# A change to a kernel

A Trainium2 kernel in raw Bass. Each change is traced through the code before it is run; then its result is given, and at the end why.

## The inputs

From the reference program:

~~~python
kernel_name = 'mk_macaron_d2_jaxref_r8_d2c130'
~~~

The reference program's inputs, by name, type and shape:

~~~text
L0_attn_x: float32 [8, 512, 128]
L0_attn_W_in: float32 [400, 128]
L0_attn_conv_w: float32 [384, 4]
L0_attn_conv_b: float32 [384]
L0_attn_A_param: float32 [16]
L0_attn_dt_bias: float32 [16]
L0_attn_W_out: float32 [128, 128]
L0_ffn_w_gate: float32 [8, 128]
L0_ffn_W1: float32 [8, 128, 512]
L0_ffn_b1: float32 [8, 512]
L0_ffn_W2: float32 [8, 512, 128]
L0_ffn_b2: float32 [8, 128]
L1_attn_W_q: float32 [128, 128]
L1_attn_W_k: float32 [128, 128]
L1_attn_W_v: float32 [128, 128]
L1_ffn_wqkv: float32 [2, 128, 1536]
L1_ffn_q_scale: float32 [2, 64]
L1_ffn_k_scale: float32 [2, 64]
L1_ffn_wo: float32 [2, 512, 128]
L1_ffn_ln_g: float32 [2, 128]
L1_ffn_ln_b: float32 [2, 128]
L1_ffn_w1: float32 [2, 128, 682]
L1_ffn_b1: float32 [2, 682]
L1_ffn_w2: float32 [2, 341, 128]
L1_ffn_b2: float32 [2, 128]
~~~

## The kernel

This version passes the check below. Parts that the changes do not touch are left out, as marked.

~~~python
import math
from contextlib import ExitStack
import numpy as np
import concourse.bass as bass
from concourse import mybir
F32 = mybir.dt.float32
F32R = mybir.dt.float32r
BF16 = mybir.dt.bfloat16
ALU = mybir.AluOpType
ACT = mybir.ActivationFunctionType
AX = mybir.AxisListType
P = 128
# ... lines 13 to 20 left out
WIN = 64
# ... lines 22 to 25 left out
HID = 341
MC = 3
MW = 114
# ... lines 29 to 45 left out
SS_SCALE = 65536.0
# ... lines 47 to 51 left out
START = 1
# ... lines 53 to 57 left out
    def sem(self, name):
        self.sems.append(self.nc.alloc_semaphore(name=name))
        return self.sems[-1]
# ... lines 61 to 77 left out
def split_weights(dve, pairs, sem, count):
    for raw, hi, lo in pairs:
# ... lines 80 to 82 left out
        dve.tensor_tensor(lo, raw, hi, ALU.subtract).then_inc(sem, 1)
        count += 1
    return count
def load_phase(nc, m, w, x_in, consts, x_sorted):
    with Phase(nc) as c:
# ... lines 88 to 104 left out
        def _(sp):
# ... lines 106 to 109 left out
            sp.dma_start(m.before[:], consts["before"]).then_inc(rest_in, 16)
# ... lines 111 to 188 left out
class Norm:
    def __init__(self, nc, c, m, name, cb, vb, shift=False, switch=False):
# ... lines 191 to 193 left out
        sem = lambda n: c.sem(f"{name}_{n}")
        self.taken, self.centred, self.squared = sem("taken"), sem("centred"), sem("squared")
        self.varied, self.logged, self.scaled, self.normed = sem("varied"), sem("logged"), sem("scaled"), sem("normed")
# ... lines 197 to 201 left out
    def take(self, eng, n, src, b, after=None):
        eng.wait_ge(self.centred, START + n)
        if self.shift:
            eng.tensor_copy(self.xs[:P // 2, :], src[:P // 2, bass.ds(b * T, T)]).then_inc(self.taken, 1)
            eng.tensor_copy(self.xs[P // 2:, 1:], src[P // 2:, bass.ds(b * T, T - 1)]).then_inc(self.taken, 1)
        else:
            eng.tensor_copy(self.xs[:], seq(src, b)).then_inc(self.taken, 1)
    def centre(self, pe, n, src=None):
        if src is None:
            pe.wait_ge(self.taken, START + (n + 1) * (1 + self.shift))
        pe.wait_ge(self.normed, START + n)
        pe.matmul(self.m.ps[:, self.cb, :], self.m.center[:], self.xs[:] if src is None else src, start=True,
                  stop=True).then_inc(self.centred, 1)
    def square(self, act, n):
        act.wait_ge(self.centred, START + n + 1)
        act.wait_ge(self.varied, START + n)
        act.activation(self.sq[:], self.m.ps[:, self.cb, :], ACT.Square).then_inc(self.squared, 1)
    def variance(self, pe, n):
        pe.wait_ge(self.squared, START + n + 1)
        pe.wait_ge(self.logged, START + n)
        pe.matmul(self.m.ps[:, self.vb, :], self.m.mean_of[:], self.sq[:], start=True, stop=True).then_inc(self.varied, 1)
    def scale(self, act, n):
        if self.switch:
            act.preload_act_table_set(EXP_LN)
        act.wait_ge(self.varied, START + n + 1)
        act.wait_ge(self.normed, START + n)
        act.activation(self.rstd[:], self.m.ps[:, self.vb, :], ACT.Ln, bias=self.m.eps[:, 0:1]).then_inc(self.logged, 1)
        act.wait_ge(self.logged, START + n + 1)
        act.activation(self.rstd[:], self.rstd[:], ACT.Exp, scale=-0.5).then_inc(self.scaled, 1)
    def norm(self, dve, n, out=None):
        dve.wait_ge(self.scaled, START + n + 1)
        dve.tensor_tensor(self.out[:] if out is None else out, self.m.ps[:, self.cb, :], self.rstd[:],
                          ALU.mult).then_inc(self.normed, 1)
# ... lines 235 to 238 left out
def dispatch_phase(nc, m, app, w, route, x_sorted, y_sorted):
    WAYS = 2
    LB, XB, PB = 4, [5, 6], 7
    with Phase(nc) as c:
        name = f"moe{app}d"
        sb = lambda n, s, d=F32: c.enter_context(nc.sbuf_tensor(f"{name}_{n}", s, d))
        sem = lambda n: c.sem(f"{name}_{n}")
# ... lines 246 to 263 left out
        def _(pe):
            def tokens(n):
                pe.wait_ge(lns[n % WAYS].normed, START + n // WAYS + 1)
# ... lines 267 to 312 left out
        def _(dve):
# ... lines 314 to 319 left out
            def gates(n):
# ... lines 321 to 323 left out
                dve.tensor_tensor(gate[:], l3, peak[:].unsqueeze(2).to_broadcast([P, TT, NE]),
                                  ALU.subtract).then_inc(peeled, 1)
# ... lines 326 to 420 left out
def experts_phase(nc, m, app, w, route, x_sorted, y_sorted):
# ... lines 422 to 424 left out
    with Phase(nc) as c:
        name = f"moe{app}e"
        sb = lambda n, s, d=F32: c.enter_context(nc.sbuf_tensor(f"{name}_{n}", s, d))
        sem = lambda n: c.sem(f"{name}_{n}")
# ... lines 429 to 433 left out
        x_turned, xh_done, split, up_done, biased = (sem(n) for n in ("x_turned", "xh_done", "split", "up_done", "biased"))
        y_copied = sem("y_copied")
        scattered, gathered = c.zero_sem(f"{name}_scattered"), c.zero_sem(f"{name}_gathered")
        gelued, g_turned, gh_done, gl_done, down_done, y_done = (
            sem(n) for n in ("gelued", "g_turned", "gh_done", "gl_done", "down_done", "y_done"))
# ... lines 439 to 442 left out
        def _(pe):
            def turn_x(i, k):
                pe.wait_ge(x_in[k % 2], START + 16 * GROUP * (i + k // 2 + 1))
                pe.wait_ge(split, START + 2 * i + k)
# ... lines 447 to 449 left out
            def up(i, q, e):
                if q % GROUP == 0:
                    pe.wait_ge(split, START + 2 * i + q // GROUP + 1)
                pe.wait_ge(biased, START + ROUND * i + q - 1)
                cols = bass.ds(e * T, T)
                flat = lambda t: t[:].rearrange("p e t -> p (e t)")[:, cols]
                k, t = q // GROUP, q % GROUP
                mm3(pe, m.ps[:, UB[q % 2], :], (xh[:, k, t, :], xl[:, k, t, :]),
                    (flat(w.w1h), flat(w.w1l))).then_inc(up_done, 1)
            def turn_g(i, q):
                pe.wait_ge(gelued, START + ROUND * i + q + 1)
# ... lines 461 to 497 left out
        def _(act):
# ... lines 499 to 501 left out
            def gelu(i, q):
                act.wait_ge(biased, START + ROUND * i + q + 1)
                act.wait_ge(g_turned, START + ROUND * i + q - 1)
                act.activation(g[:, q % 2, :, :].rearrange("p k d -> p (k d)"), pre[:, q % 2, :], ACT.Gelu).then_inc(gelued, 1)
            def upper(i, q):
                act.wait_ge(g_turned, START + ROUND * i + q + 1)
                act.wait_ge(down_done, START + ROUND * i + q - 1)
                act.activation(gh[:, q % 2, :, :].rearrange("p k d -> p (k d)"), m.ps[:, GB[q % 2], :],
                               ACT.Copy).then_inc(gh_done, 1)
# ... lines 511 to 527 left out
        def _(dve):
            def keep_x(i, k):
                dve.wait_ge(xh_done, START + 2 * i + k + 1)
                dve.tensor_tensor(xl[:, k % 2, :, :].rearrange("p t d -> p (t d)"), m.ps[:, XB, :],
                                  xh[:, k % 2, :, :].rearrange("p t d -> p (t d)"), ALU.subtract).then_inc(split, 1)
            def bias(i, q, e):
                dve.wait_ge(up_done, START + ROUND * i + q + 1)
                dve.wait_ge(gelued, START + ROUND * i + q - 1)
                dve.tensor_tensor(pre[:, q % 2, :], m.ps[:, UB[q % 2], :], w.b1[:, bass.ds(e * T, T)], ALU.add).then_inc(biased, 1)
            def lower(i, q):
                dve.wait_ge(gh_done, START + ROUND * i + q + 1)
                dve.tensor_tensor(gl[:, q % 2, :, :].rearrange("p k d -> p (k d)"), m.ps[:, GB[q % 2], :],
                                  gh[:, q % 2, :, :].rearrange("p k d -> p (k d)"), ALU.subtract).then_inc(gl_done, 1)
# ... lines 541 to 590 left out
        def _(sp):
# ... lines 592 to 608 left out
            for n in range(NTILE // GROUP):
                at = rows_of(n - 1, 1) if n else None
                ahead = rows_of(n + 2, 1)
# ... lines 612 to 622 left out
def combine_phase(nc, m, app, route, y_sorted):
    with Phase(nc) as c:
        name = f"moe{app}c"
        sb = lambda n, s: c.enter_context(nc.sbuf_tensor(f"{name}_{n}", s, F32))
        sem = lambda n: c.sem(f"{name}_{n}")
# ... lines 628 to 640 left out
        def _(dve):
# ... lines 642 to 645 left out
            for n in range(NB):
# ... lines 647 to 650 left out
                for t in range(TT):
                    dve.tensor_scalar(acc[:, n % 2, t, :], route.yg[:, n, 0, t, :], route.share[:, n, 0, t:t + 1], None,
                                      ALU.mult).then_inc(first_done, 1)
# ... lines 654 to 674 left out
        route.index, route.share = sb("index", [P, NB, TOP, TT], mybir.dt.uint32), sb("share", [P, NB, TOP, TT])
# ... lines 676 to 688 left out
def ssm_phase(nc, m, ins):
    with Phase(nc) as c:
        sb = lambda n, s, d=F32: c.enter_context(nc.sbuf_tensor(f"ssm_{n}", s, d))
        sem = lambda n: c.sem(f"ssm_{n}")
# ... lines 693 to 739 left out
        def _(pe):
# ... lines 741 to 751 left out
            for b in range(NB):
                if b + 1 < NB:
                    ln.centre(pe, b + 1, m.x[:, (b + 1) * T:(b + 2) * T])
                if b == NB - 1:
                    pe.wait_ge(ln.normed, START + NB)
# ... lines 757 to 787 left out
        def _(act):
            def softplus(i):
                act.wait_ge(absd, START + 2 - i)
                act.activation(ez[:, i, :], az[:, i, :], ACT.Exp, scale=-1.0).then_inc(exped, 1)
                act.wait_ge(exped, START + 2 - i)
                act.activation(lz[:, i, :], ez[:, i, :], ACT.Ln, bias=1.0).then_inc(logged, 1)
            def decays(i):
                act.wait_ge(cum_done, START + 2 - i)
                act.activation(fall[:, i, :], cum[:, i, :], ACT.Exp, scale=-1.0).then_inc(curves, 1)
# ... lines 797 to 813 left out
        def _(dve):
# ... lines 815 to 829 left out
            def decay(i):
# ... lines 831 to 833 left out
                dve.tensor_tensor_scan(cum[:, i, :], chunk_mask[:], z[:, i, :], 0.0, ALU.mult, ALU.add).then_inc(cum_done, 1)
# ... lines 835 to 838 left out
            def head_states(p):
                s = p % 2
                dve.wait_ge(xrep, START + p + 1)
                dve.tensor_tensor(d1[:, s, :], m.ps[:, XB[s], :], be[:], ALU.mult).then_inc(d1_done, 1)
# ... lines 843 to 846 left out
                dve.tensor_tensor(cg[:, s, :], g[:, s, :], ce[:], ALU.mult).then_inc(cg_done, 1)
# ... lines 848 to 881 left out
            for b in range(NB + 1):
                if b < NB:
# ... lines 884 to 886 left out
                    dve.tensor_tensor(yb[:, b % 2, :], m.ps[:, b % 2, :], y[:], ALU.mult).then_inc(yb_done, 1)
# ... lines 888 to 917 left out
def gated_weights(nc, c, m, ins):
# ... lines 919 to 922 left out
    for l in range(2):
# ... lines 924 to 928 left out
        w.bias, w.b2 = sb(f"w1_bias{l}", [P, 2 * MC]), sb(f"b2_{l}", [P, 1])
        w.tables = sb(f"tables{l}", [P, TT, 4, DH])
        ws.append(w)
    with Phase(nc) as s:
# ... lines 933 to 935 left out
        scales, lnw, b1 = tb("qk_scales", [P, 2, 4, DH]), tb("ln_w", [P, 2, 2]), tb("b1_raw", [P, 2, 2 * MC])
# ... lines 937 to 961 left out
        def _(dve):
            n = 0
            dve.memset(m.ps[:, 0:2, :2 * MC], 0.0).then_inc(cleared, 1)
# ... lines 965 to 969 left out
            for l, w in enumerate(ws):
# ... lines 971 to 976 left out
                dve.tensor_tensor(w.tables[:], w.tables[:], scales[:, l, :, :].unsqueeze(1).to_broadcast([P, TT, 4, DH]),
                                  ALU.mult).then_inc(steps, 1)
                n += 1
                dve.wait_ge(biased, l + 1)
                dve.tensor_tensor(w.bias[:], m.ps[:, l, :2 * MC], b1[:, l, :], ALU.add).then_inc(steps, 1)
                dve.tensor_scalar(raw1, raw1, lnw[:, l, 0:1], None, ALU.mult).then_inc(steps, 1)
# ... lines 983 to 988 left out
        def _(pe):
            pe.wait_ge(rest_in, REST)
            pe.wait_ge(cleared, 1)
            for l in range(2):
                pe.wait_ge(raw_in[l], 32)
                for i in range(2 * MC):
                    lo = (i // MC) * HID + (i % MC) * MW
                    n = min(MW, HID - (i % MC) * MW)
# ... lines 997 to 999 left out
def macaron_phase(nc, m, app, ws):
    A, K, S, O, V, F, G = 0, 1, 2, 4, 5, 6, 7
    NT = T // P
    NI = 2 * NB
    NU = NI * NT
    H2 = 2
    width = [MW, MW, HID - 2 * MW]
    PV_BASE = START + NT
    live = lambda k: not isinstance(k, int) or 0 <= k < NU
    there = lambda j: not isinstance(j, int) or 0 <= j < NI
    with Phase(nc) as c:
        name = f"mac{app}"
        sb = lambda n, s, d=F32: c.enter_context(nc.sbuf_tensor(f"{name}_{n}", s, d))
        sem = lambda n: c.sem(f"{name}_{n}")
        hs = sb("hs", [P, T])
        hh, hl = sb("hh", [P, T], F32R), sb("hl", [P, T], F32R)
# ... lines 1016 to 1020 left out
        v, v_even = sb("v", [P, NT, NHD, DH]), sb("v_even", [P, NT, NHD, DH])
        probs, nmax = sb("probs", [P, H2, HP, P]), sb("nmax", [P, H2, HP])
        psum, prec = sb("psum", [P, H2, HP]), sb("prec", [P, H2, HP])
        pts, ot = sb("pts", [P, H2, T]), sb("ot", [P, HP, P])
        fs, fq, fr, fn = sb("fs", [P, T]), sb("fq", [P, T]), sb("fr", [P, T]), sb("fn", [P, T])
        fh, fl = sb("fh", [P, T], F32R), sb("fl", [P, T], F32R)
        gate, prod = sb("gate", [P, MC, T]), sb("prod", [P, MC, T])
        zeroed, blanked = sem("zeroed"), sem("blanked")
        taken, hi_done, split = sem("taken"), sem("hi_done"), sem("split")
        qk_projected, v_projected = sem("qk_projected"), sem("v_projected")
        rotated, squared, added = sem("rotated"), sem("squared"), sem("added")
        ss_done, ss_logged, rn_done, clipped, normed = sem("ss_done"), sem("ss_logged"), sem("rn_done"), sem("clipped"), sem("normed")
        q_turned, k_turned, qt_kept, kt_kept = sem("q_turned"), sem("k_turned"), sem("qt_kept"), sem("kt_kept")
        sim_done, maxed = sem("sim_done"), [sem(f"maxed{r}") for r in range(H2)]
        exped, recip = [sem(f"exped{r}") for r in range(H2)], sem("recip")
        shared = [sem(f"shared{r}") for r in range(H2)]
        pt_done, pt_kept = [sem(f"pt_done{r}") for r in range(H2)], [sem(f"pt_kept{r}") for r in range(H2)]
# ... lines 1038 to 1044 stand in the diff
        V_MOVES = [16 if t == 0 else 32 for t in range(NT)]
        layer = lambda j, lay: j // NB if isinstance(j, int) else lay
        start_of = lambda j, lay: (j - NB * layer(j, lay)) * T
        @block.tensor
        def _(pe):
            def project(k, j, t, lay, which):
                if not live(k):
                    return
                w = ws[layer(j, lay)]
                cols = slice(t * P, (t + 1) * P)
# ... lines 1055 to 1065 stand in the diff
                if live(k - 2):
                    pe.wait_ge((qt_kept, kt_kept)[which], START + k - 1)
                mm3(pe, m.ps[:, A + which, :], x, (w.h[:, which, :], w.l[:, which, :])).then_inc(qk_projected, 1)
            def turn_qk(k, t):
                if not live(k):
                    return
                if live(k + 1):
                    pe.wait_ge(rotated, START + k + 2)
                pe.wait_ge(normed, START + k + 1)
                for which, kept, done in ((1, kt_kept, k_turned), (0, qt_kept, q_turned)):
                    if not live(k + 1):
                        pe.wait_ge(kept, START + k)
                    for p in range(HP):
                        tr = pe.transpose(m.ps[:, A + which, p * P:(p + 1) * P], qkn[:, t % 2, which, p * P:(p + 1) * P], m.ident[:])
                    tr.then_inc(done, 1)
            def sims(n, t):
                if not live(n):
                    return
                for r in range(H2):
                    if live(n - 1):
# ... lines 1086 to 1091 left out
                for p in range(HP):
                    for k in range(2):
                        for r in range(H2):
                            rows = slice(DH * r, DH * r + DH)
# ... lines 1096 to 1100 left out
            def turn_probs(n, r):
                if not live(n):
                    return
                pe.wait_ge(shared[r], START + n + 1)
                for p in range(HP):
                    tr = pe.transpose(m.ps[:, S + r, p * P:(p + 1) * P], probs[:, r, p, :], m.ident[:])
                tr.then_inc(pt_done[r], 1)
            def values(k, j, t):
                if not live(k):
# ... lines 1110 to 1113 left out
                for r in range(H2):
                    pe.wait_ge(pt_kept[r], START + k + 1)
                for p in range(HP):
                    for half in range(2):
                        for r in range(H2):
                            cols = slice(p * P + half * WIN, p * P + (half + 1) * WIN)
                            mm = pe.matmul(m.ps[r * DH:(r + 1) * DH, O, cols], (v_even, v)[half][:, t, H2 * p + r, :],
                                           pts[:, r, cols], start=True, stop=True)
                mm.then_inc(pv_done, 1)
            def output(k, j, lay):
                if not live(k):
                    return
                wo = ws[layer(j, lay)].wo
                pe.wait_ge(ot_kept, START + k + 1)
                for p in range(HP):
                    mm = pe.matmul(m.ps[:, O, :P], wo[:, p, :], ot[:, p, :], start=(p == 0), stop=(p == HP - 1))
                mm.then_inc(y_done, 1)
            def centre(j):
                if not there(j):
                    return
                pe.wait_ge(f_taken, START + 2 * (j + 1))
                pe.wait_ge(gated, START + MC * j)
                pe.matmul(m.ps[:, F, :], m.center[:], fs[:], start=True, stop=True).then_inc(f_centred, 1)
            def variance(j):
# ... lines 1138 to 1144 stand in the diff
                    return
                w = ws[layer(j, lay)]
                pe.wait_ge(f_split, START + j + 1)
                pe.wait_ge(sem_, START + count)
                cols = slice(part * HID + i * MW, part * HID + i * MW + width[i])
                mm3(pe, m.ps[:width[i], bank, :], (w.w1h[:, cols], w.w1l[:, cols]), (fh[:], fl[:])).then_inc(up_done, 1)
            def down(j, lay):
                if not there(j):
# ... lines 1153 to 1158 stand in the diff
            def item(i, lay=None):
                for t in range(NT):
                    n = i * NT + t
                    before = (i, t - 1) if t else (i - 1, NT - 1)
# ... lines 1163 to 1192 stand in the diff
            with pe.Fori(2, NB - 2) as i:
                item(i, 0)
            for i in range(NB - 2, NB + 2):
                item(i)
            with pe.Fori(NB + 2, NI - 2) as i:
                item(i, 1)
# ... lines 1199 to 1201 left out
        def _(act):
            def square(k):
                if not live(k):
                    return
                act.wait_ge(qk_projected, START + 2 * k + 2)
                act.wait_ge(ss_done, START + k)
                act.activation(squares[:], m.ps[:, A:A + 2, :], ACT.Square).then_inc(squared, 1)
            def scale(k):
                if not live(k):
                    return
                act.wait_ge(ss_done, START + k + 1)
                act.wait_ge(clipped, START + k)
                act.activation(rn[:], ss[:], ACT.Ln, bias=m.tiny[:, 0:1], scale=SS_SCALE).then_inc(ss_logged, 1)
                act.wait_ge(ss_logged, START + k + 1)
                act.activation(rn[:], rn[:], ACT.Exp, scale=-0.5, bias=m.unscale[:, 1:2]).then_inc(rn_done, 1)
            def keep_v(k, j, t):
                if not live(k):
                    return
                act.wait_ge(v_projected, START + k + 1)
                if live(k - NT):
                    act.wait_ge(pv_done, PV_BASE + k - NT + 1)
                    last, at = (j, t - 3) if t == 3 else (j - 1, t + 1)
                    act.wait_ge(v_copied[at], START + V_MOVES[at] * (last + 1))
                act.activation(v[:, t, :, :].rearrange("q h d -> q (h d)"), m.ps[:, V, :], ACT.Copy).then_inc(v_kept, 1)
            def keep_kt(k, t):
                if not live(k):
                    return
                act.wait_ge(k_turned, START + k + 1)
                if live(k - 3):
# ... lines 1231 to 1233 left out
            def exps(k, r):
                if not live(k):
# ... lines 1236 to 1242 left out
            def keep_turned(k, r):
                if not live(k):
# ... lines 1245 to 1248 left out
            def f_square(j):
                if not there(j):
                    return
                act.wait_ge(f_centred, START + j + 1)
                act.wait_ge(f_varied, START + j)
                act.activation(fq[:], m.ps[:, F, :], ACT.Square).then_inc(f_squared, 1)
            def f_scale(j):
                if not there(j):
                    return
                act.wait_ge(f_varied, START + j + 1)
                act.wait_ge(f_normed, START + j)
                act.activation(fr[:], m.ps[:, G, :], ACT.Ln, bias=m.eps[:, 0:1]).then_inc(f_logged, 1)
                act.wait_ge(f_logged, START + j + 1)
                act.activation(fr[:], fr[:], ACT.Exp, scale=-0.5).then_inc(f_scaled, 1)
            def gelu(j, lay, i):
                if not there(j):
                    return
                w = ws[layer(j, lay)]
                act.wait_ge(up_done, START + 2 * MC * j + i + 1)
                act.wait_ge(gated, START + MC * j)
                act.activation(gate[:width[i], i, :], m.ps[:width[i], (F, G, V)[i], :], ACT.Gelu,
                               bias=w.bias[:width[i], MC + i:MC + i + 1]).then_inc(gelued, 1)
            def item(i, lay=None):
                for t in range(NT):
# ... lines 1273 to 1296 stand in the diff
            for i in range(-1, 2):
                item(i)
            with act.Fori(2, NB - 2) as i:
                item(i, 0)
            for i in range(NB - 2, NB + 2):
                item(i)
            with act.Fori(NB + 2, NI - 2) as i:
                item(i, 1)
            for i in range(NI - 2, NI + 2):
# ... lines 1306 to 1317 stand in the diff
                w = ws[layer(j, lay)]
                dve.wait_ge(squared, START + k + 1)
                dve.wait_ge(added, START + k)
                for i in range(2):
                    q = m.ps[:, A:A + 2, :].rearrange("q k (h s j) -> q k h s j", s=2, j=DH // 2)
                    table = w.tables[:, t, i::2, :].rearrange("q k (s j) -> q k s j", s=2)
                    turn = dve.tensor_tensor(turned[:, i, :, :].rearrange("q k (h s j) -> q k h s j", s=2, j=DH // 2),
                                             q[:, :, :, ::-1, :] if i else q,
                                             table.unsqueeze(2).to_broadcast([P, 2, NHD, 2, DH // 2]), ALU.mult)
                turn.then_inc(rotated, 1)
            def norms(k):
                if not live(k):
                    return
                dve.wait_ge(squared, START + k + 1)
                dve.wait_ge(ss_logged, START + k)
                dve.tensor_reduce(ss[:], squares[:].rearrange("q k (h d) -> q k h d", d=DH), AX.X, ALU.add).then_inc(ss_done, 1)
            def clip(k):
                if not live(k):
                    return
                dve.wait_ge(rn_done, START + k + 1)
                dve.wait_ge(normed, START + k)
                dve.tensor_scalar(rc[:], rn[:], 1e12, None, ALU.min).then_inc(clipped, 1)
            def keep_qt(k):
                if not live(k):
                    return
                dve.wait_ge(q_turned, START + k + 1)
                dve.wait_ge(sim_done, START + k)
                dve.tensor_copy(qt[:].rearrange("q p k -> q (p k)"), m.ps[:, A, :]).then_inc(qt_kept, 1)
            def maxima(k, r):
                if not live(k):
# ... lines 1348 to 1351 left out
            def reciprocals(k):
                if not live(k):
                    return
                for r in range(H2):
                    dve.wait_ge(exped[r], START + k + 1)
                    dve.wait_ge(shared[r], START + k)
                dve.reciprocal(prec[:], psum[:]).then_inc(recip, 1)
            def keep_out(k):
                if not live(k):
                    return
                dve.wait_ge(pv_done, PV_BASE + k + 1)
                dve.wait_ge(y_done, START + k)
                dve.tensor_copy(ot[:].rearrange("q p k -> q (p k)"), m.ps[:, O, :]).then_inc(ot_kept, 1)
            def add_out(k, j, t, lay):
                if not live(k):
                    return
# ... lines 1368 to 1389 stand in the diff
                w = ws[layer(j, lay)]
                dve.wait_ge(up_done, START + 2 * MC * j + MC + i + 1)
                dve.wait_ge(gelued, START + MC * j + i + 1)
                dve.wait_ge(down_done, START + j)
                dve.scalar_tensor_tensor(out=prod[:width[i], i, :], in0=m.ps[:width[i], (F, G, F)[i], :],
                                         scalar=w.bias[:width[i], i:i + 1], in1=gate[:width[i], i, :],
                                         op0=ALU.add, op1=ALU.mult).then_inc(gated, 1)
            def f_add(j, lay):
                if not there(j):
                    return
                l = layer(j, lay)
                cols = bass.ds(start_of(j, lay), T)
                dve.wait_ge(down_done, START + j + 1)
                dve.scalar_tensor_tensor(out=m.u[:, cols], in0=m.ps[:, G, :], scalar=ws[l].b2[:, 0:1], in1=m.u[:, cols],
                                         op0=ALU.add, op1=ALU.add).then_inc(f_added, 1)
                if l == 1:
                    dve.wait_ge(f_added, START + j + 1)
                    dve.scalar_tensor_tensor(out=m.x[:, cols], in0=m.u[:, cols], scalar=0.5, in1=m.x[:, cols],
                                             op0=ALU.mult, op1=ALU.add).then_inc(x_done, 1)
            def item(i, lay=None):
                for t in range(NT):
                    n = i * NT + t
# ... lines 1412 to 1442 stand in the diff
                item(i)
            with dve.Fori(2, NB - 2) as i:
                item(i, 0)
            for i in range(NB - 2, NB + 2):
                item(i)
            with dve.Fori(NB + 2, NI - 2) as i:
# ... lines 1449 to 1452 left out
        def _(pool):
            def shifted(dst, sem_, j, lay):
                cols = start_of(j, lay)
                pool.tensor_copy(dst[:P // 2, :], m.u[:P // 2, bass.ds(cols, T)]).then_inc(sem_, 1)
                pool.tensor_copy(dst[P // 2:, 1:], m.u[P // 2:, bass.ds(cols, T - 1)]).then_inc(sem_, 1)
            def take(j, lay):
                if not there(j):
                    return
                pool.wait_ge(split, START + 2 * j)
                if layer(j, lay) == 1:
                    pool.wait_ge(f_added, START + j - NB + 1)
                shifted(hs, taken, j, lay)
                pool.wait_ge(taken, START + 2 * (j + 1))
            def await_upper(j, s):
                if not there(j):
                    return
                pool.wait_ge(taken, START + 2 * (j + 1))
                if there(j - 1):
                    pool.wait_ge(v_projected, START + NT * (j - 1) + 2 * (s + 1))
            def upper(j, s):
                if not there(j):
# ... lines 1474 to 1479 stand in the diff
                pool.wait_ge(u_done, START + NT * (j + 1))
                pool.wait_ge(f_centred, START + j)
                shifted(fs, f_taken, j, lay)
                pool.wait_ge(f_taken, START + 2 * (j + 1))
            def add(k):
                if not live(k):
                    return
                pool.wait_ge(rotated, START + k + 1)
                pool.wait_ge(normed, START + k)
                pool.tensor_tensor(sums[:], turned[:, 0, :, :], turned[:, 1, :, :], ALU.add).then_inc(added, 1)
            def norm(k, t):
                if not live(k):
                    return
                pool.wait_ge(clipped, START + k + 1)
                pool.wait_ge(added, START + k + 1)
                if live(k - 2):
                    pool.wait_ge(q_turned, START + k - 1)
                    pool.wait_ge(k_turned, START + k - 1)
                pool.tensor_tensor(qkn[:, t % 2, :, :].rearrange("q k (h d) -> q k h d", d=DH),
                                   sums[:].rearrange("q k (h d) -> q k h d", d=DH),
                                   rc[:].unsqueeze(3).to_broadcast([P, 2, NHD, DH]), ALU.mult).then_inc(normed, 1)
            def share(k, r):
                if not live(k):
                    return
# ... lines 1504 to 1536 stand in the diff
            for i in range(NB - 2, NB + 2):
                item(i)
            with pool.Fori(NB + 2, NI - 2) as i:
                item(i, 1)
            for i in range(NI - 2, NI + 2):
                item(i)
        @block.sync
        def _(sp):
            def even(j, t):
                k = j * NT + t
                sp.wait_ge(v_kept, START + k + 1)
                sp.wait_ge(pv_done, PV_BASE + k - NT + 1)
# ... lines 1549 to 1552 left out
            with sp.Fori(0, NI) as j:
                for t in range(NT):
                    even(j, t)
            for t in range(NT):
                sp.wait_ge(v_copied[t], START + V_MOVES[t] * NI)
def global_phase(nc, m, ins):
    with Phase(nc) as c:
        sb = lambda n, s, d=F32: c.enter_context(nc.sbuf_tensor(f"glob_{n}", s, d))
        sem = lambda n: c.sem(f"glob_{n}")
# ... lines 1562 to 1568 left out
        w_in, steps, hi_done, split, projected = sem("w_in"), sem("steps"), sem("hi_done"), sem("split"), sem("projected")
# ... lines 1570 to 1572 left out
        Q, K, V, SS = 2, 3, 4, 5
# ... lines 1574 to 1577 left out
        def _(pool):
            ln.take(pool, 0, m.x, 0)
            ln.take(pool, 1, m.x, 1)
            with pool.Fori(0, NB) as b:
                ln.take(pool, b + 2, m.x, b + 2)
        @block.tensor
        def _(pe):
            ln.centre(pe, 0)
            ln.variance(pe, 0)
            ln.centre(pe, 1)
            with pe.Fori(0, NB) as b:
                ln.variance(pe, b + 1)
                pe.wait_ge(split, START + b + 1)
# ... lines 1591 to 1602 left out
                ln.centre(pe, b + 2)
        @block.scalar
        def _(act):
            act.preload_act_table_set(EXP_LN)
            ln.square(act, 0)
            ln.scale(act, 0)
            ln.square(act, 1)
            with act.Fori(0, NB) as b:
                ln.scale(act, b + 1)
# ... lines 1612 to 1618 left out
                for i in (1, 0):
# ... lines 1620 to 1622 left out
                    act.activation(rn[:, i, :], m.ps[:, SS + i, :], ACT.Ln, bias=m.tiny[:, 0:1],
                                   scale=SS_SCALE).then_inc(ss_logged, 1)
                    act.wait_ge(ss_logged, START + 2 * b + 2 - i)
                    act.activation(rn[:, i, :], rn[:, i, :], ACT.Exp, scale=-0.5,
                                   bias=m.unscale[:, 1:2]).then_inc(rn_done, 1)
                ln.square(act, b + 2)
        @block.vector
        def _(dve):
            def halves(n):
                dve.wait_ge(projected, START + 3 * n)
                dve.wait_ge(ln.normed, START + n + 1)
                dve.tensor_copy(xh[:], ln.out[:]).then_inc(hi_done, 1)
                dve.wait_ge(hi_done, START + n + 1)
                dve.tensor_tensor(xl[:], ln.out[:], xh[:], ALU.subtract).then_inc(split, 1)
# ... lines 1637 to 1641 left out
            with dve.Fori(0, NB) as b:
                dve.wait_ge(split, START + b + 1)
                ln.norm(dve, b + 1)
                dve.wait_ge(rn_done, START + 2 * b + 1)
                dve.scalar_tensor_tensor(out=kn[:], in0=rn[:, 1, :], scalar=1e12, in1=m.ps[:, K, :], op0=ALU.min,
                                         op1=ALU.mult).then_inc(k_scaled, 1)
# ... lines 1648 to 1654 left out
                dve.scalar_tensor_tensor(out=qn[:], in0=rn[:, 0, :], scalar=1e12, in1=m.ps[:, Q, :], op0=ALU.min,
                                         op1=ALU.mult).then_inc(q_scaled, 1)
                dve.wait_ge(feated, START + b + 1)
                dve.wait_ge(q_scaled, START + b + 1)
                dve.scalar_tensor_tensor(out=seq(m.x, b), in0=qn[:], scalar=feat[:, 0:1], in1=seq(m.x, b),
                                         op0=ALU.mult, op1=ALU.add).then_inc(x_done, 1)
IDENT = np.eye(P, dtype=np.float32)
def constants():
# ... lines 1663 to 1668 left out
    k["before"] = np.tile((e[None, :] < e[:, None]).astype(np.float32), (P, 1, 1))
# ... lines 1670 to 1684 left out
    seen = (key <= q + WIN) & (key >= q)
# ... lines 1686 to 1696 left out
    scale = (base[None, :] ** power[:, None]).astype(f32)
# ... lines 1698 to 1710 left out
        m.eps, m.before = sb("eps", [P, 1]), sb("before", [P, NE, NE])
        m.ps = c.enter_context(nc.psum_tensor("banks", [P, 8, T], F32))
# ... lines 1713 to 1780 left out
~~~

## The check

Each version is built for the chip and then run in the instruction-level simulator with its race detector on. The run must end, and the outputs must be finite and agree with the reference within bounds. A version can fail by a data race, a semaphore race, a deadlock, NaN or inf, wrong values, a read of memory that it has not written, or a refusal by the build. The simulator fills memory that was never written with NaN and refuses most reads of bytes that still belong to an earlier tile. The race detector takes semaphore waits and drains, with what follows from them, as order. Queue order serves between TensorE's matmuls and transposes, except in the row-tile case below; on another engine it does not order a compute instruction's write after an earlier compute instruction's read, whatever the distance. It also counts as data races, when nothing orders them, two engines on one PSUM bank and 32-partition quadrant, reads included; two matmuls from different row tiles of one tiling mode into one bank and quadrant; and two Pool instructions in which different Q7 cores both read or both write the same 16 partitions, the cores being counted from each operand's start partition. A wait on an engine's compute instruction covers its earlier compute instructions. Most reads of SBUF or PSUM bytes last written under another tensor's name are refused, padding included.

## Change 1, to the kernel above

~~~diff
--- before.py
+++ after.py
@@ -1038,7 +1038,7 @@
         pv_done, ot_kept, y_done, u_done, v_kept = sem("pv_done"), sem("ot_kept"), sem("y_done"), sem("u_done"), sem("v_kept")
         v_copied = [sem(f"v_copied{t}") for t in range(NT)]
         f_taken, f_centred, f_squared, f_varied = sem("f_taken"), sem("f_centred"), sem("f_squared"), sem("f_varied")
-        f_logged, f_scaled, f_normed, f_high, f_split = sem("f_logged"), sem("f_scaled"), sem("f_normed"), sem("f_high"), sem("f_split")
+        f_logged, f_scaled, f_normed, f_upped, f_split = sem("f_logged"), sem("f_scaled"), sem("f_normed"), sem("f_upped"), sem("f_split")
         up_done, gelued, gated, down_done, f_added, x_done = (
             sem("up_done"), sem("gelued"), sem("gated"), sem("down_done"), sem("f_added"), sem("x_done"))
         block = c.block()
@@ -1055,11 +1055,11 @@
                 x = hh[:, cols], hl[:, cols]
                 if which == 2:
                     pe.wait_ge(v_kept, START + k)
-                    if t == NT - 1 and there(j - 2):
+                    if t == 2 and there(j - 2):
                         pe.wait_ge(gelued, START + MC * (j - 1))
                     mm3(pe, m.ps[:, V, :], x, (w.h[:, 2, :], w.l[:, 2, :])).then_inc(v_projected, 1)
                     return
-                if which == 0 and t % 2 == 0:
+                if which == 1 and t % 2 == 0:
                     pe.wait_ge(split, START + 2 * j + t // 2 + 1)
                 if isinstance(k, int) and k == 1:
                     pe.wait_ge(rotated, START + 1)
@@ -1138,7 +1138,8 @@
                 if not there(j):
                     return
                 pe.wait_ge(f_squared, START + j + 1)
-                pe.wait_ge(f_added, START + j)
+                if there(j - 1):
+                    pe.wait_ge(gated, START + MC * (j - 1) + 2)
                 pe.matmul(m.ps[:, G, :], m.mean_of[:], fq[:], start=True, stop=True).then_inc(f_varied, 1)
             def up(j, lay, part, i, bank, sem_, count):
                 if not there(j):
@@ -1153,6 +1154,8 @@
                     return
                 w = ws[layer(j, lay)]
                 pe.wait_ge(gated, START + MC * (j + 1))
+                if there(j + 1):
+                    pe.wait_ge(f_logged, START + j + 2)
                 for i in range(MC):
                     mm = pe.matmul(m.ps[:, G, :], w.w2[:width[i], i, :], prod[:width[i], i, :], start=(i == 0), stop=(i == MC - 1))
                 mm.then_inc(down_done, 1)
@@ -1163,30 +1166,30 @@
                     ahead = (i + (t + 3) // NT, (t + 3) % NT)
                     sims(n, t)
                     turn_qk(n + 1, (t + 1) % NT)
+                    if t == 3:
+                        up(i - 1, lay, 0, 0, F, gelued, MC * (i - 1) + 1)
                     values(n - 1, *before)
-                    if t == 2:
-                        centre(i - 1)
-                    project(n + 3, *ahead, lay, 0)
-                    project(n + 3, *ahead, lay, 1)
-                    output(n - 1, before[0], lay)
-                    project(n + 3, *ahead, lay, 2)
-                    if t == 3:
-                        up(i - 1, lay, 1, 0, F, f_normed, i)
-                    turn_probs(n, 0)
-                    if t == 0:
-                        up(i - 2, lay, 0, 1, G, gelued, MC * (i - 2) + 2)
-                    if t == 3:
-                        up(i - 1, lay, 1, 1, G, f_logged, i)
-                    turn_probs(n, 1)
                     if t == 0:
                         up(i - 2, lay, 0, 2, F, gated, MC * (i - 2) + 1)
+                    project(n + 3, *ahead, lay, 1)
                     if t == 1:
+                        centre(i - 1)
+                    if t == 3:
+                        up(i - 1, lay, 0, 1, G, gelued, MC * (i - 1) + 2)
+                    project(n + 3, *ahead, lay, 0)
+                    if t == 2:
                         down(i - 2, lay)
+                    project(n + 3, *ahead, lay, 2)
+                    turn_probs(n, 0)
+                    if t == 1:
+                        variance(i - 1)
+                    turn_probs(n, 1)
                     if t == 2:
-                        variance(i - 1)
-                    if t == 3:
+                        up(i - 1, lay, 1, 0, F, f_normed, i)
+                        up(i - 1, lay, 1, 1, G, f_added, i - 1)
+                    output(n - 1, before[0], lay)
+                    if t == 2:
                         up(i - 1, lay, 1, 2, V, v_kept, min(n + 4, NU) if isinstance(n, int) else n + 4)
-                        up(i - 1, lay, 0, 0, F, gelued, MC * (i - 1) + 1)
             pe.sem_inc(pv_done, PV_BASE - START)
             for i in range(-1, 2):
                 item(i)
@@ -1273,24 +1276,22 @@
                     n = i * NT + t
                     ahead = (i + (t + 3) // NT, (t + 3) % NT)
                     exps(n, 0)
-                    if t == 3 and there(i - 1):
+                    if t == 1:
+                        f_square(i - 1)
+                    scale(n + 2)
+                    square(n + 3)
+                    if t == 2 and there(i - 1):
                         act.preload_act_table_set(GELU)
-                    square(n + 3)
-                    if t == 2:
-                        f_square(i - 1)
-                    keep_v(n + 3, *ahead)
-                    if t == 3:
-                        gelu(i - 1, lay, 0)
                     keep_turned(n, 0)
                     keep_turned(n, 1)
+                    if t == 1:
+                        f_scale(i - 1)
+                    keep_v(n + 3, *ahead)
                     if t == 2:
-                        f_scale(i - 1)
-                    if t == 3:
-                        gelu(i - 1, lay, 1)
-                        gelu(i - 1, lay, 2)
+                        for k in range(MC):
+                            gelu(i - 1, lay, k)
                         if there(i - 1):
                             act.preload_act_table_set(EXP_LN)
-                    scale(n + 3)
                     keep_kt(n + 2, (t + 2) % NT)
                     exps(n + 1, 1)
             act.preload_act_table_set(EXP_LN)
@@ -1306,12 +1307,6 @@
                 item(i)
         @block.vector
         def _(dve):
-            def lower(j, s):
-                if not there(j):
-                    return
-                cols = slice(s * H2 * P, (s + 1) * H2 * P)
-                dve.wait_ge(hi_done, START + 2 * j + s + 1)
-                dve.tensor_tensor(hl[:, cols], hs[:, cols], hh[:, cols], ALU.subtract).then_inc(split, 1)
             def rotate(k, j, t, lay):
                 if not live(k):
                     return
@@ -1368,22 +1363,18 @@
                 cols = bass.ds(start_of(j, lay) + t * P, P)
                 dve.wait_ge(y_done, START + k + 1)
                 dve.tensor_tensor(m.u[:, cols], m.ps[:, O, :P], m.u[:, cols], ALU.add).then_inc(u_done, 1)
+            def f_upper(j):
+                if not there(j):
+                    return
+                dve.wait_ge(f_scaled, START + j + 1)
+                dve.wait_ge(up_done, START + 2 * MC * j)
+                dve.tensor_tensor(fh[:], m.ps[:, F, :], fr[:], ALU.mult).then_inc(f_upped, 1)
             def f_norm(j):
                 if not there(j):
                     return
                 dve.wait_ge(f_scaled, START + j + 1)
+                dve.wait_ge(f_split, START + j)
                 dve.tensor_tensor(fn[:], m.ps[:, F, :], fr[:], ALU.mult).then_inc(f_normed, 1)
-            def f_upper(j):
-                if not there(j):
-                    return
-                dve.wait_ge(f_normed, START + j + 1)
-                dve.wait_ge(up_done, START + 2 * MC * j)
-                dve.tensor_copy(fh[:], fn[:]).then_inc(f_high, 1)
-            def f_lower(j):
-                if not there(j):
-                    return
-                dve.wait_ge(f_high, START + j + 1)
-                dve.tensor_tensor(fl[:], fn[:], fh[:], ALU.subtract).then_inc(f_split, 1)
             def product(j, lay, i):
                 if not there(j):
                     return
@@ -1412,31 +1403,25 @@
                     before = (i, t - 1) if t else (i - 1, NT - 1)
                     ahead = (i + (t + 3) // NT, (t + 3) % NT)
                     maxima(n, 0)
-                    if t == 3:
-                        f_norm(i - 1)
-                    keep_out(n - 1)
-                    if t == 0:
-                        product(i - 2, lay, 0)
-                    if t == 3:
+                    if t == 1:
+                        product(i - 2, lay, 2)
+                    keep_qt(n + 1)
+                    if t == 2:
                         f_upper(i - 1)
                     reciprocals(n)
-                    if t == 1:
+                    norms(n + 2)
+                    if t == 0:
                         product(i - 2, lay, 1)
-                    clip(n + 2)
-                    if t == 0:
-                        lower(i + 1, 0)
-                    if t == 1:
-                        product(i - 2, lay, 2)
                     if t == 2:
-                        lower(i + 1, 1)
+                        f_norm(i - 1)
                         f_add(i - 2, lay)
                     if t == 3:
-                        f_lower(i - 1)
+                        product(i - 1, lay, 0)
+                    keep_out(n - 1)
+                    clip(n + 2)
+                    rotate(n + 3, *ahead, lay)
                     add_out(n - 1, *before, lay)
-                    rotate(n + 3, *ahead, lay)
-                    norms(n + 3)
                     maxima(n + 1, 1)
-                    keep_qt(n + 2)
             dve.memset(v_even[:P // 2, 0, :, :], 0.0).then_inc(zeroed, 1)
             dve.memset(kt[:, :, :WIN], 0.0).then_inc(zeroed, 1)
             for i in range(-1, 2):
@@ -1474,6 +1459,18 @@
                     return
                 cols = slice(s * H2 * P, (s + 1) * H2 * P)
                 pool.tensor_copy(hh[:, cols], hs[:, cols]).then_inc(hi_done, 1)
+            def lower(j, s):
+                if not there(j):
+                    return
+                cols = slice(s * H2 * P, (s + 1) * H2 * P)
+                pool.wait_ge(hi_done, START + 2 * j + s + 1)
+                pool.tensor_tensor(hl[:, cols], hs[:, cols], hh[:, cols], ALU.subtract).then_inc(split, 1)
+            def f_lower(j):
+                if not there(j):
+                    return
+                pool.wait_ge(f_upped, START + j + 1)
+                pool.wait_ge(f_normed, START + j + 1)
+                pool.tensor_tensor(fl[:], fn[:], fh[:], ALU.subtract).then_inc(f_split, 1)
             def f_take(j, lay):
                 if not there(j):
                     return
@@ -1504,33 +1501,46 @@
                 pool.wait_ge(recip, START + k + 1)
                 pool.tensor_tensor(probs[:, r, :, :], probs[:, r, :, :], prec[:, r, :].unsqueeze(2).to_broadcast([P, HP, P]),
                                    ALU.mult).then_inc(shared[r], 1)
+            def settle(n):
+                if live(n):
+                    pool.wait_ge(shared[1], START + n + 1)
+                if live(n + 2):
+                    pool.wait_ge(added, START + n + 3)
             def item(i, lay=None):
                 for t in range(NT):
                     n = i * NT + t
+                    if t == 3:
+                        await_upper(i + 2, 0)
+                    share(n, 0)
+                    share(n, 1)
+                    if t == 2:
+                        f_lower(i - 1)
+                        if there(i + 2):
+                            settle(n)
+                            if there(i - 1):
+                                pool.wait_ge(f_split, START + i)
+                            take(i + 2, lay)
+                    if t == 3:
+                        upper(i + 2, 0)
                     if t < H2:
-                        await_upper(i + 1, t)
-                    share(n, 0)
-                    if t < H2:
-                        upper(i + 1, t)
-                    share(n, 1)
-                    if t == 3 and there(i + 2):
-                        if live(n):
-                            pool.wait_ge(shared[1], START + n + 1)
-                        if live(n + 2):
-                            pool.wait_ge(added, START + n + 3)
-                        take(i + 2, lay)
+                        lower(i + 1, t)
+                    if t == 0:
+                        await_upper(i + 1, 1)
                     norm(n + 2, (t + 2) % NT)
-                    if t == 1 and there(i - 1):
-                        pool.wait_ge(shared[1], START + (min(n + 1, NU) if isinstance(n, int) else n + 1))
-                        if live(n + 2):
-                            pool.wait_ge(normed, START + n + 3)
-                        f_take(i - 1, lay)
+                    if t == 0:
+                        upper(i + 1, 1)
+                        if there(i - 1):
+                            settle(n)
+                            if live(n + 2):
+                                pool.wait_ge(normed, START + n + 3)
+                            if there(i + 1):
+                                pool.wait_ge(hi_done, START + 2 * (i + 2))
+                            f_take(i - 1, lay)
                     add(n + 3)
             pool.memset(hs[P // 2:, 0:1], 0.0).then_inc(blanked, 1)
             pool.memset(fs[P // 2:, 0:1], 0.0).then_inc(blanked, 1)
             pool.wait_ge(blanked, START + 2)
-            take(0, None)
-            for i in range(-1, 2):
+            for i in range(-2, 2):
                 item(i)
             with pool.Fori(2, NB - 2) as i:
                 item(i, 0)
~~~

### Trace

1. Hunks in order.
- `f_high` becomes `f_upped`.
- `project`: the gelu wait moves to tile `t == 2`, and the `split` wait to `which == 1`.
- `variance` (bank G) waits on `gated` MC*(j-1)+2 instead of `f_added`.
- `down` (G) gains `f_logged` j+2.
- The PE item is reordered: banks F, G, V, A, O.
- The ScalarE item is reordered, with `scale(n+2)` and the table loads moved.
- `lower` moves from DVE to Pool (`hl`).
- `f_upper` now multiplies PSUM into `fh`, `f_norm` waits `f_split`, and `f_lower` moves to Pool (`fl`).
- The DVE item is reordered, with `norms(n+2)` and `keep_qt(n+1)`.
- The Pool item is reordered with `settle`, and starts at -2.

2. Bank A. PE item n runs `turn_qk(n+1)`, then projects n+3, which=1 first. `turn_qk(n+1)` waits `rotated` n+3, so rotate(n+2) has read both banks, and rotate waits `squared`. Project n+3 waits `kt_kept` and `qt_kept` START+n+2, so both copies of k=n+1 are out. `keep_qt(n+1)` now sits in DVE item n. It needs turn_qk(n+1) and sims(n), both ahead of the projection on PE. First trips: project(1) has no transpose before it and takes `rotated` START+1. Project(2) at n=-1 follows turn_qk(0), which waits rotated 2. Both `which` values keep their waits, and `split` is taken before the first of the pair.

3. Could the norm chain lock? norms(n+2) waits squared n+3 (ScalarE item n-1) and ss_logged n+2 (scale(n+1), item n-1). scale(n+2) waits ss_done n+3 and clipped n+2. square(n+3) waits ss_done n+3, which norms(n+2) gives in the same item. norms stands behind reciprocals(n), which needs exps(n,0), ahead of scale, and exps(n,1), from item n-1. clip(n+2) follows rn_done n+3. The chain runs forward, and `squares`, `ss`, `rn` and `rc` each keep their reuse wait.

4. Bank G over item i, with j=i-1. At t=1 variance(j) waits `gated` MC*(i-2)+2, so product(i-2,1), the last reader of G, has finished. f_scale's Ln reads G. At t=2 down(i-2) waits `f_logged` START+i, which is that Ln. f_add(i-2) reads G, and up(j,1,1,G) waits `f_added` START+i-1, which is f_add(i-2). Then up(j,0,1,G) waits gelued MC*j+2, and product 1 reads. For j=0 there is no earlier product. For j=NI-1 there is no next variance, so the skipped `f_logged` wait loses nothing.

5. Bank F. centre(j) at t=1 waits gated MC*j, all three products of i-2. f_upper and f_norm read F after f_scaled. up(j,1,0,F) waits f_normed START+i, and f_upper is earlier on DVE, so it is covered. gelu 0, up(0,0), product 0 (t=3), up(0,2) (next t=0, gated MC*j+1) and product 2 follow. `up_done` runs 1,2,3 for part 1 and 4,5,6 for part 0, matching gelu's i+1 and product's MC+i+1.

6. Bank V. At t=2, project V of n+3 precedes up(j,1,2,V), which waits v_kept n+4. The next V projection is in item t=3, whose ahead tile is 2 with j'=i+1. It waits gelued START+MC*i, all gelus of i-1. The condition's `t == 2` fits that shift. At the tail no projection follows: up(NI-1,V) waits v_kept NU, and gelu(NI-2,2) lies behind product 2, whose `gated` centre(NI-1) awaited.

7. SBUF reuse in the feed-forward part. `fh`: f_upper waits up_done 6j. `fl`: f_lower waits f_upped, so the same up_done covers it. `fn`: f_norm waits f_split START+j. `fr`: f_scale waits f_normed START+j, behind both DVE readers. `prod`: product waits down_done START+j. `gate`: gelu waits gated MC*j. `fl` now gets fn minus the rounded product, the same values as before. Pool tensor_tensor has only SBUF operands here, as the Trainium skill's PSUM page demands in its rule that GpSimd cannot touch PSUM.

8. `hh`/`hl`. upper(i+2,0) at t=3 waits v_projected NT*(i+1)+2, done by PE at t=2. upper(i+1,1) at t=0 waits NT*i+4, given by PE in the same item before turn_probs. Projection V is third for each tile, so it covers `which` 1 and 0. lower(j,0) waits hi_done 2j+1, lower(j,1) waits 2j+2, and both precede take(j+1), which waits split 2(j+1). Projection tile 0 of j=i+1 comes at t=1, after lower(i+1,0) at t=0. Tile 2 comes at t=3, after lower(i+1,1) at t=1.

9. Start of Pool. Item -2: at t=2 take(0) runs with only the memsets ahead, awaited by `blanked`. At t=3 upper(0,0) follows. Item -1: lower(0,0), upper(0,1), lower(0,1), add(0), then take(1). settle(-2) waits added START+1, and that add covers the lower before it. Removing the standalone `take(0, None)` is thus made good.

10. Pool core conflict: the copy starting at partition 64 runs on other cores than full-height instructions do, and the Trainium skill's GPSIMD page says consecutive Pool instructions are no barrier between cores. Before take(i+2) the last instruction is f_lower(i-1), awaited by f_split START+i, or share(2,1) at i=0, awaited by settle. Before f_take(i-1) the last is upper(i+1,1), awaited by hi_done START+2(i+2). At i=NI-1 it is norm, awaited by normed n+3.

11. At i=NI, settle(NU) emits nothing, and the old min(n+1, NU) wait is gone. Is share(NU-1,1) unordered with the copy? f_take waits u_done START+NU. add_out(NU-1) waits y_done, output waits ot_kept, keep_out waits pv_done, values waits pt_kept, and that follows turn_probs, which waits `shared[1]` NU. That chain closes it (the body of keep_turned is partly left out). Both kinds of take end by waiting on their own copies.

12. Does f_take at Pool t=0 block its own supply? It needs add_out(n-1) at the end of DVE item n, behind rotate(n+3), clip(n+2) and output(n-1). Those need share(n), added n+3 and normed n+2, all issued earlier on Pool. norm(n+2), which PE needs for turn_qk(n+2), is also ahead of f_take.

13. At t=2 f_lower stands before norm(n+2). It needs f_normed, behind keep_qt(n+1), reciprocals and norms, with f_scale from t=1. None needs Pool's later work. f_square at t=1 needs centre, which needs f_take (t=0) and product 2, early in DVE t=1. up V at PE's end of t=2 feeds the gelus, behind keep_v. No cycle appears.

14. Table sets: at t=2 the exps and scale precede the GELU load, only copies and gelus follow, then EXP_LN returns. f_scale sits at t=1 under EXP_LN.

15. Weighing: no fault remains. The riskiest access is the last f_take beside share(NU-1,1), ordered through `pool.wait_ge(u_done, START + NT * (j + 1))`. Next is variance into G before down, closed by the `gated` and `f_logged` waits. The forecast is a pass.

Verdict before the run: it passes the check (chance of passing: 86 in 100).

### Result

The version passed the check. It also gave the right result on a Trainium2 chip.

## Why change 1 passed

A near version failed with a data race:

~~~text
RaceCondition: Serialization hazard (Pool instruction with Q7 core 4 reading SBUF partitions 64-79 then Pool instruction with Q7 core 0 reading SBUF partitions 64-79): the earlier instruction is Pool instruction #329 and engine Pool is only synchronized with Pool instructions through #328 when the current instruction issues; two Q7 cores both reading, or both writing, the same 16 SBUF partitions at the same time can corrupt data and hang the Pool engine (seen on trn2 hardware). Make the Pool engine wait for the earlier instruction's completion before it issues the current one.
Earlier instruction:
[cut]
~~~

From that version to this one:

~~~diff
--- before.py
+++ after.py
@@ -1518,4 +1518,6 @@
                         if there(i + 2):
                             settle(n)
+                            if there(i - 1):
+                                pool.wait_ge(f_split, START + i)
                             take(i + 2, lay)
                     if t == 3:
~~~

The easiest place to break is Pool's item at `t == 2`. There `f_lower(i - 1)` reads `fn` and `fh` on all 128 partitions from start 0, so core 4 serves 64-79. `take(i + 2, lay)` then reads `m.u[P // 2:, ...]`, whose start partition 64 gives 64-79 to core 0. The Trainium skill's GPSIMD page says consecutive Pool instructions are no barrier between cores. The message adds the deciding rule: two cores reading, or both writing, the same 16 partitions need a wait for completion.

`settle(n)` awaits `shared[1]` and `added`, both raised by instructions before `f_lower`. In this version `pool.wait_ge(f_split, START + i)` awaits `f_lower(i - 1)` itself, whose `f_split` increment reaches exactly START + i.

The near version lacks that wait. Its message has core 4 reading 64-79 in #329, then core 0, with Pool synchronized only through #328. That fits `share(n, 1)` as #328 and `f_lower` as #329. This pairing is likely, since the message is cut before it names code. The old kernel had `lower` and `f_lower` on DVE, so no such Pool instruction stood before `take`.

The trace in hindsight. The forecast was right. Step 10 decided it: it names `f_lower(i-1)` as the last Pool instruction before `take(i+2)` and closes it with `f_split` at START+i, the line the near version lacks. Its counts for `f_take` also recount: `upper(i+1,1)` brings `hi_done` to START+2(i+2), and `norm(n+2)` brings `normed` to START+n+3.

Step 11 rested partly on the left-out body of `keep_turned`, and step 3 on that of `exps`. The pass settles, for the simulator's checks, the tail copy of step 11 and the absence of a cycle argued in steps 12 and 13; the chip run gave the right result.

To carry over. When a full-height compute instruction moves onto Pool ahead of a copy that starts at partition 64, check that a wait on that very instruction's semaphore or on a later Pool compute instruction's, a wait on another engine's semaphore whose chain leads back to one of these (as `u_done` does in step 11), or an explicit drain, stands between them; a wait on an earlier Pool instruction does not cover it.
